# A change to a kernel

A Trainium2 kernel in raw Bass. Each change is traced through the code before it is run; then its result is given, and at the end why.

## The inputs

From the reference program:

~~~python
kernel_name = 'mk_conv_seq_d4_conv_nchw256_d85dd5'
~~~

The reference program's inputs, by name, type and shape:

~~~text
x: float32 [1, 256, 64, 64]
L0_conv_Wf: float32 [256, 256]
L0_conv_Wg: float32 [256, 256]
L0_conv_Wh: float32 [256, 256]
L0_conv_Wv: float32 [256, 256]
L0_conv_Wm: float32 [256, 256]
L1_conv_wq: float32 [32, 256]
L1_conv_bq: float32 [32]
L1_conv_wk: float32 [32, 256]
L1_conv_bk: float32 [32]
L1_conv_wv: float32 [256, 256]
L1_conv_bv: float32 [256]
L1_conv_gamma: float32 [1]
L2_conv_Wq: float32 [256, 256]
L2_conv_bq: float32 [256]
L2_conv_Wk: float32 [256, 256]
L2_conv_bk: float32 [256]
L2_conv_Wv: float32 [256, 256]
L2_conv_bv: float32 [256]
L2_conv_Wo: float32 [256, 256]
L2_conv_bo: float32 [256]
L3_conv_g_w: float32 [128, 256]
L3_conv_g_b: float32 [128]
L3_conv_theta_w: float32 [128, 256]
L3_conv_theta_b: float32 [128]
L3_conv_phi_w: float32 [128, 256]
L3_conv_phi_b: float32 [128]
L3_conv_W_w: float32 [256, 128]
L3_conv_W_b: float32 [256]
~~~

## The kernel

This version passes the check below.

~~~python
import concourse.bass as bass
from concourse import mybir
from contextlib import ExitStack
F32 = mybir.dt.float32
F32R = mybir.dt.float32r
ALU = mybir.AluOpType
ACT = mybir.ActivationFunctionType
AX = mybir.AxisListType
C, T, P = 256, 4096, 128
CH = C // P
LB = 512
NB = T // LB
NC = T // P
GRID = 16
RING = 8
STACK32 = dict(q_parts=((0, 0, 0), (0, 32, 1), (0, 64, 0)), k_parts=((0, 0, 0), (0, 32, 0), (0, 64, 1)),
               products=((0, 0, 96),), shift=(0, 96), shift_product=0, k_slots=1, q_slots=1)
STACK64 = dict(q_parts=((0, 0, 0), (0, 64, 1), (1, 0, 0)), k_parts=((0, 0, 0), (0, 64, 0), (1, 0, 1)),
               products=((0, 0, 128), (1, 1, 64)), shift=(1, 64), shift_product=1, k_slots=2, q_slots=2)
STACK128 = dict(q_parts=((0, 0, 0), (1, 0, 1)), k_parts=((0, 0, 0), (1, 0, 1)),
                products=((0, 0, 128), (0, 1, 128), (1, 0, 128)), shift=(2, 0), shift_product=None,
                k_slots=2, q_slots=2)
PE_GROUPS = (1, 3, 5, 7)
NOT_PE = tuple(c for c in range(NC) if c // 4 not in PE_GROUPS)
EVEN = tuple(range(0, NC, 2))
LAYERS = (
    dict(heads=8, dq=32, dv=32, scale=32 ** -0.5, pe_groups=PE_GROUPS, pool_chunks=NOT_PE, **STACK32),
    dict(heads=1, dq=32, dv=256, scale=1.0, pe_groups=(), pool_chunks=EVEN, **STACK32),
    dict(heads=4, dq=64, dv=64, scale=64 ** -0.5, pe_groups=(), pool_chunks=EVEN, **STACK64),
    dict(heads=1, dq=128, dv=128, scale=1.0, pe_groups=(), pool_chunks=EVEN, **STACK128),
)
B_L1_QK, B_L1_V, B_GAMMA, B_L2_Q, B_L2_K, B_L2_V, B_L2_O = 0, 1, 3, 4, 6, 8, 10
B_L3_Q, B_L3_K, B_L3_V, B_L3_O, B_ZERO, B_COLS = 12, 13, 14, 15, 17, 18
K_IDENT, K_ONES, K_SUM32, K_SUM64, K_COLS = 0, P, 2 * P, 2 * P + 32, 2 * P + 96
def wait_count(eng, sem, value):
    if isinstance(value, int) and value <= 0:
        return
    eng.wait_ge(sem, value)
class Memory:
    def __init__(self, nc, ctx):
        def sb(name, shape, dt=F32):
            return ctx.enter_context(nc.sbuf_tensor(name, shape, dt))
        self.x = sb("x", [P, CH, T])
        self.qk = sb("qk", [P, 27 * 1024], F32R)
        self.v = sb("v", [P, 8192])
        self.probs = sb("probs", [P, RING, LB])
        self.sums = sb("sums", [P, 2, 2, LB])
        self.total = sb("total", [P, LB])
        self.z = sb("z", [P, 2, LB])
        self.recip = sb("recip", [P, LB])
        self.bias = sb("bias", [P, B_COLS])
        self.const = sb("const", [P, K_COLS])
        self.rowmax = sb("rowmax", [P, 4, NB])
        self.negmax = sb("negmax", [P, 4])
        self.shift = sb("shift", [P, 4, 2])
        self.ones2 = sb("ones2", [2, P], F32R)
        self.psum = [ctx.enter_context(nc.psum_tensor(f"bank{i}", [P, 2, LB], F32)) for i in range(4)]
        def dram(name, shape, dt):
            return nc.dram_tensor(name, shape, dt, kind="Internal").ap()
        self.q_dram = dram("q_dram", (2, C, T), F32)
        self.k_dram = dram("k_dram", (2, C, T), F32)
        self.v_dram = dram("v_dram", (T, C), F32)
        self.z_dram = dram("z_dram", (C, T), F32)
    def bank(self, i):
        return self.psum[i // 2][:, i % 2, :]
def load_phase(nc, sem, m, x, bias, const):
    loaded = sem("inputs_loaded")
    with nc.Block() as block:
        @block.sync
        def _(sp):
            for half in range(CH):
                sp.dma_start(m.x[:, half, :], x[half * P:(half + 1) * P, :]).then_inc(loaded, 16)
            sp.dma_start(m.bias[:, :], bias).then_inc(loaded, 16)
            sp.dma_start(m.const[:, :], const).then_inc(loaded, 16)
            sp.wait_ge(loaded, 64)
def weights_view(m, cols):
    return m.probs[:, :, :].rearrange("p a b -> p (a b)")[:, 0:CH * cols].rearrange("p (k n) -> p k n", k=CH)
def passes(eng, trips, body):
    body(0)
    if trips > 1:
        with eng.Fori(1, trips) as trip:
            body(trip)
def project_phase(nc, sem, m, layer, w):
    cfg = LAYERS[layer]
    cols = w.shape[1]
    wt = weights_view(m, cols)
    hi = [m.qk[:, s * LB:(s + 1) * LB] for s in range(4)]
    lo = [m.qk[:, (4 + s) * LB:(5 + s) * LB] for s in range(4)]
    vs = [m.v[:, s * LB:(s + 1) * LB] for s in range(4)]
    w_loaded = sem(f"w_loaded{layer}")
    qk_done, hi_done, lo_done = sem(f"qk_done{layer}"), sem(f"hi_done{layer}"), sem(f"lo_done{layer}")
    v_done, v_copied = sem(f"v_done{layer}"), sem(f"v_copied{layer}")
    qk_stored = [sem(f"qk_stored{layer}_{s}") for s in range(4)]
    v_stored = [sem(f"v_stored{layer}_{s}") for s in range(4)]
    groups, rows = ((2, P), (1, 64), (4, P), (2, P))[layer]
    trips, body = ((1, 32), (2, 4), (4, 8), (4, 4))[layer]
    trip_px = body // groups * LB
    stores = (4, 4, 2, 2)[layer]
    v_trips, v_body = (4, 4) if layer == 0 else (1, NC)
    v_col = (2 * C, 64, 2 * C, C)[layer]
    v_n = LB if layer == 0 else cfg["heads"] * cfg["dv"]
    def bias_of(i):
        col = (B_ZERO, B_L1_QK, B_L2_Q + i % groups, B_L3_Q + i % groups)[layer]
        return m.bias[0:rows, col:col + 1]
    with nc.Block() as block:
        @block.tensor
        def _(pe):
            pe.wait_ge(w_loaded, 16 * CH)
            def qk_tiles(trip):
                for i in range(body):
                    wait_count(pe, lo_done, trip * body + i - 3)
                    for k in range(CH):
                        if layer == 0:
                            lhs, rhs = m.x[:, k, i * P:(i + 1) * P], wt[:, k, 0:LB]
                        else:
                            lhs = wt[:, k, i % groups * rows:(i % groups + 1) * rows]
                            rhs = m.x[:, k, bass.ds(trip * trip_px + i // groups * LB, LB)]
                        mm = nc.tensor.matmul(m.bank(i % 4)[0:rows, :], lhs, rhs, start=k == 0, stop=k == CH - 1)
                    mm.then_inc(qk_done, 1)
            def v_tiles(trip):
                for i in range(v_body):
                    wait_count(pe, v_copied, trip * v_body + i - 3)
                    for k in range(CH):
                        if layer == 0:
                            lhs = wt[:, k, v_col + i % CH * P:v_col + (i % CH + 1) * P]
                            rhs = m.x[:, k, bass.ds(trip * (2 * LB) + i // CH * LB, LB)]
                        else:
                            lhs, rhs = m.x[:, k, i * P:(i + 1) * P], wt[:, k, v_col:v_col + v_n]
                        mm = nc.tensor.matmul(m.bank(4 + i % 4)[:, 0:v_n], lhs, rhs, start=k == 0, stop=k == CH - 1)
                    mm.then_inc(v_done, 1)
            passes(pe, trips, qk_tiles)
            passes(pe, v_trips, v_tiles)
        @block.scalar
        def _(act):
            def round_hi(trip):
                for i in range(body):
                    act.wait_ge(qk_done, trip * body + i + 1)
                    wait_count(act, qk_stored[i % 4], (trip * (body // 4) + i // 4) * (16 * stores))
                    nc.scalar.activation(hi[i % 4][0:rows, :], m.bank(i % 4)[0:rows, :], ACT.Identity,
                                         bias=bias_of(i)).then_inc(hi_done, 1)
            passes(act, trips, round_hi)
        @block.vector
        def _(dve):
            def round_lo(trip):
                for i in range(body):
                    dve.wait_ge(hi_done, trip * body + i + 1)
                    nc.vector.scalar_tensor_tensor(out=lo[i % 4][0:rows, :], in0=m.bank(i % 4)[0:rows, :],
                                                   scalar=bias_of(i), in1=hi[i % 4][0:rows, :],
                                                   op0=ALU.add, op1=ALU.subtract).then_inc(lo_done, 1)
            def copy_v(trip):
                for i in range(v_body):
                    dve.wait_ge(v_done, trip * v_body + i + 1)
                    wait_count(dve, v_stored[i % 4], (trip * (v_body // 4) + i // 4) * 16)
                    nc.vector.tensor_copy(vs[i % 4][:, 0:v_n], m.bank(4 + i % 4)[:, 0:v_n]).then_inc(v_copied, 1)
            passes(dve, trips, round_lo)
            passes(dve, v_trips, copy_v)
        @block.sync
        def _(sp):
            for k in range(CH):
                sp.dma_start(wt[:, k, :], w[k * P:(k + 1) * P, :]).then_inc(w_loaded, 16)
            def store_qk(trip):
                for i in range(body):
                    sp.wait_ge(lo_done, trip * body + i + 1)
                    for part, tile in enumerate((hi[i % 4], lo[i % 4])):
                        if layer == 0:
                            at = (slice(i % 2 * P, (i % 2 + 1) * P), slice(i // 2 * C, (i // 2 + 1) * C))
                            moves = ((m.q_dram[part][at], tile[:, 0:C]), (m.k_dram[part][at], tile[:, C:2 * C]))
                        else:
                            px = bass.ds(trip * trip_px + i // groups * LB, LB)
                            if layer == 1:
                                moves = ((m.q_dram[part, 0:32, px], tile[0:32, :]), (m.k_dram[part, 0:32, px], tile[32:64, :]))
                            else:
                                g = i % groups
                                half = g % (groups // 2) * P
                                to = m.q_dram if g < groups // 2 else m.k_dram
                                moves = ((to[part, half:half + P, px], tile[:, :]),)
                        for dst, src in moves:
                            sp.dma_start(dst, src.bitcast(F32)).then_inc(qk_stored[i % 4], 16)
            v_tokens = m.v_dram.rearrange("(j h p) n -> h p j n", h=CH, p=P)
            def store_v(trip):
                for i in range(v_body):
                    sp.wait_ge(v_copied, trip * v_body + i + 1)
                    if layer == 0:
                        dst = v_tokens[i % CH][:, bass.ds(trip * 4 + i // CH * 2, 2), :]
                        src = vs[i % 4].rearrange("p (j n) -> p j n", j=2)
                    else:
                        dst, src = m.v_dram[i * P:(i + 1) * P, 0:v_n], vs[i % 4][:, 0:v_n]
                    sp.dma_start(dst, src).then_inc(v_stored[i % 4], 16)
            passes(sp, trips, store_qk)
            passes(sp, v_trips, store_v)
            for s in range(4):
                sp.wait_ge(qk_stored[s], trips * (body // 4) * 16 * stores)
                sp.wait_ge(v_stored[s], v_trips * (v_body // 4) * 16)
def attention_phase(nc, sem, m, layer):
    cfg = LAYERS[layer]
    H, dq, dv, products = cfg["heads"], cfg["dq"], cfg["dv"], cfg["products"]
    ks, qs = cfg["k_slots"], cfg["q_slots"]
    U = H * NB
    NT, per_row = 4 * T // LB, T // LB
    accs = -(-dv // P)
    width = min(dv, P)
    col_tiles = P // width
    shift_slot, shift_row = cfg["shift"]
    b_slots = max(qs, shift_slot + 1)
    n_q, n_k = len(cfg["q_parts"]), len(cfg["k_parts"])
    pool_chunks = cfg["pool_chunks"]
    pe_groups = cfg["pe_groups"]
    vec_chunks = tuple(c for c in range(NC) if c not in pool_chunks and c // 4 not in pe_groups)
    n_pool, n_vec = len(pool_chunks) - 1, max(len(vec_chunks) - 1, 0)
    group = col_tiles
    groups = NC // group
    FOLD_TILE, FOLD_AT = 13, 12
    fold_bank, shift_bank = m.bank(FOLD_TILE % 3), m.bank(3 + NC % 3)
    tiles_at = [[k for k in range(NT) if k * 29 // NT == c] for c in range(NC)]
    vec_at = [[j for j in range(n_vec) if min(vec_chunks[j + 1] + 2, NC - 1) == c] for c in range(NC)]
    at = 0
    def take(n):
        nonlocal at
        at += n
        return m.qk[:, at - n:at]
    k_still = take(ks * T).rearrange("p (s n) -> p s n", s=ks)
    k_move = take(2 * ks * T) if H > 1 else None
    q_still = take(qs * LB).rearrange("p (s n) -> p s n", s=qs)
    q_move = take(2 * b_slots * LB)
    v_head = m.v[:, 0:NC * dv].rearrange("p (c d) -> p c d", c=NC)
    rounded = m.shift[:, :, :].bitcast(F32R)
    def score_bank(c):
        return m.bank(3 + c % 3)
    def sum_step(chunks, engine, j):
        early, whole = m.sums[:, engine, 0, :], m.sums[:, engine, 1, :]
        n_early = len([c for c in chunks[1:] if c < FOLD_AT])
        before = m.probs[:, chunks[0] % RING, :] if j == 0 else early if j <= n_early else whole
        return early if j < n_early else whole, before, m.probs[:, chunks[j + 1] % RING, :]
    def moving_q(u, slot, r0, r1):
        return q_move[r0:r1, bass.ds(u % 2 * (b_slots * LB) + slot * LB, LB)]
    def moving_k(b, slot, rows, col):
        if H == 1:
            return k_still[0:rows, slot, col:col + LB]
        return k_move[0:rows, bass.ds(b // NB % 2 * (ks * T) + slot * T + col, LB)]
    def max_bank(k):
        return m.bank((k if k < FOLD_TILE else k + 1) % 3)
    pe_sum = m.bank(7)
    acc = [m.bank(6), m.bank(7)][0:accs]
    s = {n: sem(f"{n}{layer}") for n in (
        "ones_ready", "max_ready", "max_taken", "max_chained", "shift_ready", "shift_moved", "shift_copied",
        "scores_ready", "probs_ready", "values_done", "values_copied", "pool_summed", "vec_summed",
        "totals", "den_ready", "den_copied", "inverted", "z_ready", "z_stored", "k_moving_in", "q_moving_in")}
    q_still_in = [sem(f"q_still_in{layer}_{t}") for t in range(4)]
    k_still_in = [sem(f"k_still_in{layer}_{t}") for t in range(4)]
    v_in = [sem(f"v_in{layer}_{t}") for t in range(4)]
    def units(eng, unit):
        unit(0, True, False)
        with eng.Fori(1, U - 1) as u:
            unit(u, False, False)
        unit(U - 1, False, True)
    with nc.Block() as block:
        @block.tensor
        def _(pe):
            def max_tile(b, k):
                t, part = k // per_row, k % per_row
                if k == 0:
                    if H > 1:
                        pe.wait_ge(s["k_moving_in"], (b // NB + 1) * (16 * n_k))
                    elif isinstance(b, int) and b == 0:
                        for piece in range(4):
                            pe.wait_ge(k_still_in[piece], 16 * n_k)
                if part == 0:
                    pe.wait_ge(q_still_in[t], (b + 1) * (16 * n_q))
                if k == FOLD_TILE + 2:
                    wait_count(pe, s["den_copied"], b - 1)
                else:
                    wait_count(pe, s["max_taken"], b * NT + k - (1 if k in (FOLD_TILE, FOLD_TILE + 1) else 2))
                for i, (sk, sq, rows) in enumerate(products):
                    mm = nc.tensor.matmul(max_bank(k), q_still[0:rows, sq, t * P:(t + 1) * P],
                                          moving_k(b, sk, rows, part * LB), start=i == 0, stop=i == len(products) - 1)
                mm.then_inc(s["max_ready"], 1)
            def shift_rows(b):
                pe.wait_ge(s["shift_ready"], b + 1)
                wait_count(pe, s["probs_ready"], b * NC - 2)
                for t in range(4):
                    mm = nc.tensor.matmul(shift_bank[0:2, t * P:(t + 1) * P], m.shift[:, t, :],
                                          m.const[:, K_IDENT:K_IDENT + P], start=True, stop=True)
                mm.then_inc(s["shift_moved"], 1)
            def scores(u, c):
                if c == 0:
                    pe.wait_ge(s["shift_copied"], u + 1)
                    pe.wait_ge(s["q_moving_in"], (u + 1) * (16 * n_q))
                if c % 8 == 0:
                    pe.wait_ge(k_still_in[c // 8], (u // NB + 1) * (16 * n_k))
                if c != 2:
                    wait_count(pe, s["probs_ready"], u * NC + (c - 1 if c < 2 else c - 2))
                out = score_bank(c)
                for i, (sk, sq, rows) in enumerate(products):
                    rows += 2 * (i == cfg["shift_product"])
                    last = i == len(products) - 1 and cfg["shift_product"] is not None
                    mm = nc.tensor.matmul(out, k_still[0:rows, sk, c * P:(c + 1) * P], moving_q(u, sq, 0, rows),
                                          start=i == 0, stop=last)
                if cfg["shift_product"] is None:
                    mm = nc.tensor.matmul(out, m.ones2[:, :], moving_q(u, shift_slot, 0, 2), start=False, stop=True)
                mm.then_inc(s["scores_ready"], 1)
            def values(u, g):
                pe.wait_ge(s["probs_ready"], u * NC + group * (g + 1))
                if g == 0:
                    wait_count(pe, s["values_copied"], u)
                if g * group % 8 == 0:
                    pe.wait_ge(v_in[g * group // 8], (u // NB + 1) * 16)
                for c in range(group * g, group * (g + 1)):
                    r = c % group * width
                    for a in range(accs):
                        mm = nc.tensor.matmul(acc[a][r:r + width, :], v_head[:, c, a * P:a * P + width],
                                              m.probs[:, c % RING, :], start=c < group, stop=c >= NC - group)
                if g in pe_groups:
                    for c in range(group * g, group * (g + 1)):
                        r = c % group * width
                        mm = nc.tensor.matmul(pe_sum[r:r + width, :], m.const[:, K_SUM32:K_SUM32 + width],
                                              m.probs[:, c % RING, :], start=g == pe_groups[0], stop=g == pe_groups[-1])
                mm.then_inc(s["values_done"], 1)
            def denominators(u):
                pe.wait_ge(s["totals"], u + 1)
                pe.wait_ge(s["values_copied"], u + 1)
                if not (isinstance(u, int) and u >= U - 2):
                    pe.wait_ge(s["max_taken"], (u + 2) * NT + FOLD_TILE - 2)
                mm = nc.tensor.matmul(fold_bank[0:width, :], m.const[:, K_ONES:K_ONES + width], m.total[:, :],
                                      start=True, stop=True)
                if col_tiles > 1:
                    k = K_SUM32 if width == 32 else K_SUM64
                    mm = nc.tensor.matmul(fold_bank[width:2 * width, :], m.const[:, k:k + width], m.z[:, 0, :],
                                          start=True, stop=True)
                mm.then_inc(s["den_ready"], 1)
            def unit(u, first, last):
                for c in range(NC):
                    scores(u, c)
                    if not last:
                        for k in tiles_at[c]:
                            if k == FOLD_TILE and not first:
                                denominators(u - 1)
                            max_tile(u + 1, k)
                    elif c == FOLD_AT:
                        denominators(u - 1)
                    if c == NC - 1 and not last:
                        shift_rows(u + 1)
                    if (c + 1) % group == 0:
                        g = c // group
                        if g > 0:
                            values(u, g - 1)
                        elif not first:
                            values(u - 1, groups - 1)
            pe.wait_ge(s["ones_ready"], 1)
            for k in range(NT):
                max_tile(0, k)
            shift_rows(0)
            units(pe, unit)
            values(U - 1, groups - 1)
            denominators(U - 1)
        @block.scalar
        def _(act):
            def copy_shift(u):
                act.wait_ge(s["shift_moved"], u + 1)
                nc.scalar.activation(moving_q(u, shift_slot, shift_row, shift_row + 2), shift_bank[0:2, :],
                                     ACT.Copy).then_inc(s["shift_copied"], 1)
            def free_probs(u, c):
                if c % group == 0:
                    wait_count(act, s["values_done"], u * groups + (c - RING) // group + 1)
                before = c - RING
                uu = u if before >= 0 else u - 1
                before %= NC
                if before in pool_chunks:
                    wait_count(act, s["pool_summed"], uu * n_pool + max(pool_chunks.index(before), 1))
                elif before in vec_chunks:
                    wait_count(act, s["vec_summed"], uu * n_vec + max(vec_chunks.index(before), 1))
            def copy_values(u):
                act.wait_ge(s["values_done"], (u + 1) * groups)
                wait_count(act, s["z_stored"], u * (16 * accs))
                for a in range(accs):
                    op = nc.scalar.activation(m.z[:, a, :], acc[a], ACT.Copy)
                if pe_groups:
                    wait_count(act, s["totals"], u)
                    op = nc.scalar.activation(m.sums[:, 1, 1, :], pe_sum, ACT.Copy)
                op.then_inc(s["values_copied"], 1)
            def copy_denominators(u):
                act.wait_ge(s["den_ready"], u + 1)
                wait_count(act, s["z_ready"], u)
                op = nc.scalar.activation(m.recip[0:width, :], fold_bank[0:width, :], ACT.Copy)
                if col_tiles > 1:
                    op = nc.scalar.activation(m.z[0:width, 0, :], fold_bank[width:2 * width, :], ACT.Copy)
                op.then_inc(s["den_copied"], 1)
            def store_z(u):
                act.wait_ge(s["z_ready"], u + 1)
                for a in range(accs):
                    act.dma_start(m.z_dram[bass.ds(u // NB * dv + a * P, width), bass.ds(u % NB * LB, LB)],
                                  m.z[0:width, a, :]).then_inc(s["z_stored"], 16)
            def unit(u, first, last):
                for c in range(NC):
                    act.wait_ge(s["scores_ready"], u * NC + c + 1)
                    free_probs(u, c)
                    nc.scalar.activation(m.probs[:, c % RING, :], score_bank(c), ACT.Exp,
                                         scale=cfg["scale"]).then_inc(s["probs_ready"], 1)
                    if c == group - 1 and not first:
                        copy_values(u - 1)
                    if c == FOLD_AT and not first:
                        copy_denominators(u - 1)
                    if c == 24 and not first:
                        store_z(u - 1)
                if not last:
                    copy_shift(u + 1)
            copy_shift(0)
            units(act, unit)
            copy_values(U - 1)
            copy_denominators(U - 1)
            store_z(U - 1)
            act.wait_ge(s["z_stored"], U * 16 * accs)
        @block.vector
        def _(dve):
            def take_max(b, k):
                dve.wait_ge(s["max_ready"], b * NT + k + 1)
                if k == 0:
                    wait_count(dve, s["shift_ready"], b)
                nc.vector.reduce_max(m.rowmax[:, k // per_row, k % per_row:k % per_row + 1], max_bank(k),
                                     AX.X).then_inc(s["max_taken"], 1)
            def make_shift(b):
                dve.wait_ge(s["max_taken"], (b + 1) * NT)
                nc.vector.reduce_max(m.negmax[:, :], m.rowmax[:, :, :], AX.X).then_inc(s["max_chained"], 1)
                dve.wait_ge(s["max_chained"], b * 2 + 1)
                wait_count(dve, s["shift_moved"], b)
                nc.vector.tensor_scalar(rounded[:, :, 0], m.negmax[:, :], -1.0, None,
                                        ALU.mult).then_inc(s["max_chained"], 1)
                dve.wait_ge(s["max_chained"], b * 2 + 2)
                nc.vector.scalar_tensor_tensor(out=rounded[:, :, 1], in0=m.negmax[:, :], scalar=-1.0,
                                               in1=m.shift[:, :, 0], op0=ALU.mult,
                                               op1=ALU.subtract).then_inc(s["shift_ready"], 1)
            def add(u, j):
                out, before, tile_in = sum_step(vec_chunks, 1, j)
                dve.wait_ge(s["probs_ready"], u * NC + vec_chunks[j + 1] + 1)
                wait_count(dve, s["vec_summed"], u * n_vec + j)
                wait_count(dve, s["totals"], u if vec_chunks[j + 1] >= FOLD_AT else 0)
                nc.vector.tensor_tensor(out, before, tile_in, ALU.add).then_inc(s["vec_summed"], 1)
            def invert(u, piece):
                dve.wait_ge(s["den_copied"], u + 1)
                part = m.recip[0:width, piece * P:(piece + 1) * P]
                nc.vector.reciprocal(part, part).then_inc(s["inverted"], 1)
            def unit(u, first, last):
                for c in range(NC):
                    if not last:
                        for k in tiles_at[c]:
                            take_max(u + 1, k)
                            if k == NT - 1:
                                make_shift(u + 1)
                    for j in vec_at[c]:
                        add(u, j)
                    if FOLD_AT + 2 <= c < FOLD_AT + 6 and not first:
                        invert(u - 1, c - FOLD_AT - 2)
            for k in range(NT):
                take_max(0, k)
            make_shift(0)
            units(dve, unit)
            for piece in range(4):
                invert(U - 1, piece)
        @block.gpsimd
        def _(pool):
            if cfg["shift_product"] is None:
                nc.gpsimd.memset(m.ones2[:, :].bitcast(F32), 1.0).then_inc(s["ones_ready"], 1)
            else:
                nc.gpsimd.memset(k_still[shift_row:shift_row + 2, shift_slot, :].bitcast(F32), 1.0).then_inc(s["ones_ready"], 1)
            def add(u, j):
                out, before, tile_in = sum_step(pool_chunks, 0, j)
                pool.wait_ge(s["probs_ready"], u * NC + pool_chunks[j + 1] + 1)
                wait_count(pool, s["pool_summed"], u * n_pool + j)
                if pool_chunks[j + 1] >= FOLD_AT:
                    wait_count(pool, s["totals"], u)
                nc.gpsimd.tensor_tensor(out, before, tile_in, ALU.add).then_inc(s["pool_summed"], 1)
            def add_engines(u):
                pool.wait_ge(s["pool_summed"], (u + 1) * n_pool)
                if pe_groups:
                    pool.wait_ge(s["values_copied"], u + 1)
                else:
                    pool.wait_ge(s["vec_summed"], (u + 1) * n_vec)
                wait_count(pool, s["den_ready"], u)
                nc.gpsimd.tensor_tensor(m.total[:, :], m.sums[:, 0, 1, :], m.sums[:, 1, 1, :],
                                        ALU.add).then_inc(s["totals"], 1)
            def normalise(u):
                pool.wait_ge(s["inverted"], 4 * (u + 1))
                for a in range(accs):
                    op = nc.gpsimd.tensor_tensor(m.z[0:width, a, :], m.z[0:width, a, :], m.recip[0:width, :], ALU.mult)
                op.then_inc(s["z_ready"], 1)
            def unit(u, first, last):
                for j in range(n_pool):
                    if not first:
                        if pool_chunks[j] <= 5 < pool_chunks[j + 1]:
                            add_engines(u - 1)
                        if pool_chunks[j] <= FOLD_AT + 6 < pool_chunks[j + 1]:
                            normalise(u - 1)
                    add(u, j)
            units(pool, unit)
            add_engines(U - 1)
            normalise(U - 1)
        @block.sync
        def _(sp):
            def load_q(dst, part, b, first_token, n, done):
                sp.dma_start(dst.bitcast(F32), m.q_dram[part, bass.ds(b // NB * dq, dq),
                                           bass.ds(b % NB * LB + first_token, n)]).then_inc(done, 16)
            def load_q_still(b, t):
                wait_count(sp, s["max_ready"], (b - 1) * NT + (t + 1) * per_row)
                for slot, r, part in cfg["q_parts"]:
                    load_q(q_still[r:r + dq, slot, t * P:(t + 1) * P], part, b, t * P, P, q_still_in[t])
            def load_q_moving(b):
                wait_count(sp, s["scores_ready"], (b - 1) * NC + 1)
                for slot, r, part in cfg["q_parts"]:
                    load_q(moving_q(b, slot, r, r + dq), part, b, 0, LB, s["q_moving_in"])
            def load_k_moving(h):
                wait_count(sp, s["max_ready"], (h - 1) * (NB * NT) + 1)
                for slot, r, part in cfg["k_parts"]:
                    sp.dma_start(k_move[r:r + dq, bass.ds(h % 2 * (ks * T) + slot * T, T)].bitcast(F32),
                                 m.k_dram[part, bass.ds(h * dq, dq), :]).then_inc(s["k_moving_in"], 16)
            def load_piece(h, t):
                wait_count(sp, s["values_done"], h * (NB * groups) + ((t + 1) * (groups // 4) - groups))
                for slot, r, part in cfg["k_parts"]:
                    sp.dma_start(k_still[r:r + dq, slot, t * 8 * P:(t + 1) * 8 * P].bitcast(F32),
                                 m.k_dram[part, bass.ds(h * dq, dq), t * 8 * P:(t + 1) * 8 * P]).then_inc(k_still_in[t], 16)
                src = m.v_dram.rearrange("(c p) d -> p c d", p=P)[:, t * 8:(t + 1) * 8, bass.ds(h * dv, dv)]
                sp.dma_start(v_head[:, t * 8:(t + 1) * 8, :], src).then_inc(v_in[t], 16)
            def unit(u, moving, still, next_head):
                if moving:
                    load_q_moving(u + 1)
                for t in range(4):
                    if still:
                        load_q_still(u + 2, t)
                    if next_head is not None:
                        load_piece(next_head, t)
            for t in range(4):
                load_q_still(0, t)
            if H > 1:
                load_k_moving(0)
            for t in range(4):
                load_piece(0, t)
            load_q_moving(0)
            for t in range(4):
                load_q_still(1, t)
            if H > 1:
                with sp.Fori(0, H - 1) as h:
                    load_k_moving(h + 1)
                    with sp.Fori(0, NB - 1) as n:
                        unit(h * NB + n, True, True, None)
                    unit(h * NB + NB - 1, True, True, h + 1)
            with sp.Fori((H - 1) * NB, U - 2) as u:
                unit(u, True, True, None)
            unit(U - 2, True, False, None)
def finish_phase(nc, sem, m, layer, w, out):
    wt = None
    if w is not None:
        kh = w.shape[0] // P
        wt = m.probs[:, :, :].rearrange("p a b -> p (a b)")[:, 0:kh * w.shape[1]].rearrange("p (k n) -> p k n", k=kh)
    zh = 1 if layer == 3 else CH
    z_in = [m.v[:, i * 2 * LB:(i + 1) * 2 * LB].rearrange("p (k n) -> p k n", k=2) for i in range(2)]
    y = [m.v[:, (i + 2) * 2 * LB:(i + 3) * 2 * LB].rearrange("p (k n) -> p k n", k=2) for i in range(2)]
    w_in, z_loaded = sem(f"fw_in{layer}"), [sem(f"z_loaded{layer}_{i}") for i in range(2)]
    mixed, y_ready = sem(f"mixed{layer}"), sem(f"y_ready{layer}")
    z_used = mixed if layer == 0 else y_ready
    conv_done, x_done, stored = sem(f"conv_done{layer}"), sem(f"x_done{layer}"), sem(f"stored{layer}")
    mix_w, conv_w = (0, C) if layer == 0 else (None, 0)
    def block_of(pair, i):
        return pair * 2 + i
    def x_of(n):
        if layer == 0:
            return [m.x[:, k, :].rearrange("p (c j) -> p j c", j=GRID)[:, bass.ds(n * 2, 2), :] for k in range(CH)]
        return [m.x[:, k, bass.ds(n * LB, LB)] for k in range(CH)]
    with nc.Block() as block:
        @block.sync
        def _(sp):
            if w is not None:
                for k in range(kh):
                    sp.dma_start(wt[:, k, :], w[k * P:(k + 1) * P, :]).then_inc(w_in, 16)
            def pair(p):
                for i in range(2):
                    n = block_of(p, i)
                    wait_count(sp, z_used, n - 1)
                    for k in range(zh):
                        sp.dma_start(z_in[i][:, k, :], m.z_dram[k * P:(k + 1) * P, bass.ds(n * LB, LB)]).then_inc(z_loaded[i], 16)
            passes(sp, NB // 2, pair)
            if layer == 3:
                for n in range(NB):
                    sp.wait_ge(x_done, n + 1)
                    sp.dma_start(out.rearrange("(k p) n -> p k n", p=P)[:, :, n * LB:(n + 1) * LB],
                                 m.x[:, :, n * LB:(n + 1) * LB]).then_inc(stored, 16)
                sp.wait_ge(stored, 16 * NB)
        if layer != 1:
            @block.tensor
            def _(pe):
                pe.wait_ge(w_in, 16 * kh)
                def pair(p):
                    for i in range(2):
                        n = block_of(p, i)
                        if layer == 0:
                            pe.wait_ge(z_loaded[i], (p + 1) * (16 * zh))
                            wait_count(pe, y_ready, n - 1)
                            for o in range(CH):
                                for k in range(CH):
                                    mm = nc.tensor.matmul(m.psum[2 * i][:, o, :], wt[:, k, mix_w + o * P:mix_w + (o + 1) * P],
                                                          z_in[i][:, k, :], start=k == 0, stop=k == CH - 1)
                            mm.then_inc(mixed, 1)
                        pe.wait_ge(y_ready, n + 1)
                        wait_count(pe, x_done, n - 1)
                        for o in range(CH):
                            for k in range(zh):
                                mm = nc.tensor.matmul(m.psum[2 * i + 1][:, o, :], wt[:, k, conv_w + o * P:conv_w + (o + 1) * P],
                                                      y[i][:, k, :], start=k == 0, stop=k == zh - 1)
                        mm.then_inc(conv_done, 1)
                passes(pe, NB // 2, pair)
            @block.scalar
            def _(act):
                def pair(p):
                    for i in range(2):
                        n = block_of(p, i)
                        wait_count(act, conv_done, n - 1)
                        if layer == 0:
                            act.wait_ge(mixed, n + 1)
                            op = nc.scalar.activation(y[i], m.psum[2 * i][:, :, :], ACT.Copy)
                            op.then_inc(y_ready, 1)
                        else:
                            act.wait_ge(z_loaded[i], (p + 1) * (16 * zh))
                            col = {2: B_L2_V, 3: B_L3_V}[layer]
                            for k in range(zh):
                                op = nc.scalar.activation(y[i][:, k, :], z_in[i][:, k, :], ACT.Identity,
                                                          bias=m.bias[:, col + k:col + k + 1])
                            op.then_inc(y_ready, 1)
                passes(act, NB // 2, pair)
        @block.vector
        def _(dve):
            def pair(p):
                for i in range(2):
                    n = block_of(p, i)
                    if layer == 1:
                        dve.wait_ge(z_loaded[i], (p + 1) * (16 * zh))
                        wait_count(dve, x_done, n - 1)
                        for k in range(CH):
                            op = nc.vector.tensor_scalar(y[i][:, k, :], z_in[i][:, k, :], m.bias[:, B_L1_V + k:B_L1_V + k + 1],
                                                         m.bias[:, B_GAMMA:B_GAMMA + 1], ALU.add, ALU.mult)
                        op.then_inc(y_ready, 1)
                        dve.wait_ge(y_ready, n + 1)
                    else:
                        dve.wait_ge(conv_done, n + 1)
                    for k, xk in enumerate(x_of(n)):
                        if layer == 0:
                            op = nc.vector.tensor_tensor(xk, m.psum[2 * i + 1][:, k, :].rearrange("p (j c) -> p j c", j=2),
                                                         xk, ALU.add)
                        elif layer == 1:
                            op = nc.vector.tensor_tensor(xk, y[i][:, k, :], xk, ALU.add)
                        else:
                            col = {2: B_L2_O, 3: B_L3_O}[layer] + k
                            op = nc.vector.scalar_tensor_tensor(out=xk, in0=m.psum[2 * i + 1][:, k, :],
                                                                scalar=m.bias[:, col:col + 1], in1=xk,
                                                                op0=ALU.add, op1=ALU.add)
                    op.then_inc(x_done, 1)
            passes(dve, NB // 2, pair)
def build(nc, x, bias, const, proj0, proj1, proj2, proj3, fin0, fin2, fin3, out):
    with ExitStack() as ctx:
        m = Memory(nc, ctx)
        held = []
        def sem(name):
            held.append(nc.alloc_semaphore(name=name))
            return held[-1]
        load_phase(nc, sem, m, x, bias, const)
        for layer, (proj, fin) in enumerate(((proj0, fin0), (proj1, None), (proj2, fin2), (proj3, fin3))):
            project_phase(nc, sem, m, layer, proj)
            attention_phase(nc, sem, m, layer)
            finish_phase(nc, sem, m, layer, fin, out)
            nc.clear_and_free_semaphores(held)
            nc.all_engine_barrier()
            held.clear()
def _bias_table(np, i):
    table = np.zeros((P, B_COLS), np.float32)
    table[0:32, B_L1_QK] = i["L1_conv_bk"]
    table[32:64, B_L1_QK] = i["L1_conv_bq"]
    table[:, B_GAMMA] = i["L1_conv_gamma"][0]
    for col, name in ((B_L1_V, "L1_conv_bv"), (B_L2_Q, "L2_conv_bq"), (B_L2_K, "L2_conv_bk"), (B_L2_V, "L2_conv_bv"),
                      (B_L2_O, "L2_conv_bo"), (B_L3_O, "L3_conv_W_b")):
        table[:, col:col + 2] = i[name].reshape(2, P).T
    for col, name in ((B_L3_Q, "L3_conv_theta_b"), (B_L3_K, "L3_conv_phi_b"), (B_L3_V, "L3_conv_g_b")):
        table[:, col] = i[name]
    return table
def _const_table(np):
    eye = np.eye(P, dtype=np.float32)
    sum32 = np.tile(np.eye(32, dtype=np.float32), (4, 1))
    sum64 = np.tile(np.eye(64, dtype=np.float32), (2, 1))
    return np.concatenate([eye, np.ones((P, P), np.float32), sum32, sum64], axis=1)
def kernel(**inputs):
    import numpy as np
    import concourse.bacc as bacc
    from concourse.bass_utils import run_bass_kernel_spmd
    i = {k: np.asarray(v) for k, v in inputs.items()}
    def side_by_side(*names):
        return np.ascontiguousarray(np.concatenate([i[n].T for n in names], axis=1))
    arrays = {
        "x": np.ascontiguousarray(i["x"].reshape(C, T)),
        "bias": _bias_table(np, i),
        "const": _const_table(np),
        "proj0": side_by_side("L0_conv_Wf", "L0_conv_Wg", "L0_conv_Wh"),
        "proj1": side_by_side("L1_conv_wk", "L1_conv_wq", "L1_conv_wv"),
        "proj2": side_by_side("L2_conv_Wq", "L2_conv_Wk", "L2_conv_Wv"),
        "proj3": side_by_side("L3_conv_theta_w", "L3_conv_phi_w", "L3_conv_g_w"),
        "fin0": side_by_side("L0_conv_Wm", "L0_conv_Wv"),
        "fin2": side_by_side("L2_conv_Wo"),
        "fin3": side_by_side("L3_conv_W_w"),
    }
    nc = bacc.Bacc("TRN2", target_bir_lowering=False, num_devices=1)
    args = {n: nc.dram_tensor(f"in_{n}", a.shape, F32, kind="ExternalInput").ap() for n, a in arrays.items()}
    out = nc.dram_tensor("out_x", (C, T), F32, kind="ExternalOutput").ap()
    build(nc, out=out, **args)
    r = run_bass_kernel_spmd(nc, [{f"in_{n}": a for n, a in arrays.items()}], core_ids=[0])
    return r.results[0]["out_x"].reshape(1, C, 64, 64)
~~~

## The check

Each version is built for the chip and then run in the instruction-level simulator with its race detector on. The run must end, and the outputs must be finite and agree with the reference within bounds. A version can fail by a data race, a semaphore race, a deadlock, NaN or inf, wrong values, a read of memory that it has not written, or a refusal by the build. The simulator fills memory that was never written with NaN and refuses most reads of bytes that still belong to an earlier tile. The race detector takes semaphore waits and drains, with what follows from them, as order. Queue order serves between TensorE's matmuls and transposes, except in the row-tile case below; on another engine it does not order a compute instruction's write after an earlier compute instruction's read, whatever the distance. It also counts as data races, when nothing orders them, two engines on one PSUM bank and 32-partition quadrant, reads included; two matmuls from different row tiles of one tiling mode into one bank and quadrant; and two Pool instructions in which different Q7 cores both read or both write the same 16 partitions, the cores being counted from each operand's start partition. A wait on an engine's compute instruction covers its earlier compute instructions. Most reads of SBUF or PSUM bytes last written under another tensor's name are refused, padding included.

## Change 1, to the kernel above

~~~diff
--- before.py
+++ after.py
@@ -209,7 +209,9 @@
     n_pool, n_vec = len(pool_chunks) - 1, max(len(vec_chunks) - 1, 0)
     group = col_tiles
     groups = NC // group
-    FOLD_TILE, FOLD_AT = 13, 12
+    FOLD_TILE, FOLD_AT, INVERT_AT = 13, 12, (14, 17, 20, 23)
+    ADD_AT = 7
+    copy_at = {1: 0, 2: 2, 4: 4}[group]
     fold_bank, shift_bank = m.bank(FOLD_TILE % 3), m.bank(3 + NC % 3)
     tiles_at = [[k for k in range(NT) if k * 29 // NT == c] for c in range(NC)]
     vec_at = [[j for j in range(n_vec) if min(vec_chunks[j + 1] + 2, NC - 1) == c] for c in range(NC)]
@@ -243,7 +245,7 @@
     acc = [m.bank(6), m.bank(7)][0:accs]
     s = {n: sem(f"{n}{layer}") for n in (
         "ones_ready", "max_ready", "max_taken", "max_chained", "shift_ready", "shift_moved", "shift_copied",
-        "scores_ready", "probs_ready", "values_done", "values_copied", "pool_summed", "vec_summed",
+        "scores_ready", "probs_ready", "values_done", "values_copied", "pe_summed", "sum_copied", "pool_summed", "vec_summed",
         "totals", "den_ready", "den_copied", "inverted", "z_ready", "z_stored", "k_moving_in", "q_moving_in")}
     q_still_in = [sem(f"q_still_in{layer}_{t}") for t in range(4)]
     k_still_in = [sem(f"k_still_in{layer}_{t}") for t in range(4)]
@@ -309,12 +311,15 @@
                     for a in range(accs):
                         mm = nc.tensor.matmul(acc[a][r:r + width, :], v_head[:, c, a * P:a * P + width],
                                               m.probs[:, c % RING, :], start=c < group, stop=c >= NC - group)
-                if g in pe_groups:
-                    for c in range(group * g, group * (g + 1)):
-                        r = c % group * width
-                        mm = nc.tensor.matmul(pe_sum[r:r + width, :], m.const[:, K_SUM32:K_SUM32 + width],
-                                              m.probs[:, c % RING, :], start=g == pe_groups[0], stop=g == pe_groups[-1])
                 mm.then_inc(s["values_done"], 1)
+            def sum_probs(u, g):
+                if g == pe_groups[0]:
+                    wait_count(pe, s["sum_copied"], u)
+                for c in range(group * g, group * (g + 1)):
+                    r = c % group * width
+                    mm = nc.tensor.matmul(pe_sum[r:r + width, :], m.const[:, K_SUM32:K_SUM32 + width],
+                                          m.probs[:, c % RING, :], start=g == pe_groups[0], stop=g == pe_groups[-1])
+                mm.then_inc(s["pe_summed"], 1)
             def denominators(u):
                 pe.wait_ge(s["totals"], u + 1)
                 pe.wait_ge(s["values_copied"], u + 1)
@@ -329,7 +334,8 @@
                 mm.then_inc(s["den_ready"], 1)
             def unit(u, first, last):
                 for c in range(NC):
-                    scores(u, c)
+                    if c > 0:
+                        scores(u, c)
                     if not last:
                         for k in tiles_at[c]:
                             if k == FOLD_TILE and not first:
@@ -337,6 +343,8 @@
                             max_tile(u + 1, k)
                     elif c == FOLD_AT:
                         denominators(u - 1)
+                    if c == 0:
+                        scores(u, c)
                     if c == NC - 1 and not last:
                         shift_rows(u + 1)
                     if (c + 1) % group == 0:
@@ -345,12 +353,20 @@
                             values(u, g - 1)
                         elif not first:
                             values(u - 1, groups - 1)
+                    if c % 4 == 1 and c > 5 and c // 4 - 2 in pe_groups:
+                        sum_probs(u, c // 4 - 2)
+                    if c in (1, 5) and c // 4 + 6 in pe_groups and not first:
+                        sum_probs(u - 1, c // 4 + 6)
             pe.wait_ge(s["ones_ready"], 1)
             for k in range(NT):
                 max_tile(0, k)
             shift_rows(0)
             units(pe, unit)
+            if pe_groups and pe_groups[-2] == 6:
+                sum_probs(U - 1, 6)
             values(U - 1, groups - 1)
+            if pe_groups and pe_groups[-1] == 7:
+                sum_probs(U - 1, 7)
             denominators(U - 1)
         @block.scalar
         def _(act):
@@ -366,17 +382,20 @@
                 before %= NC
                 if before in pool_chunks:
                     wait_count(act, s["pool_summed"], uu * n_pool + max(pool_chunks.index(before), 1))
-                elif before in vec_chunks:
+                elif before // 4 in pe_groups:
+                    wait_count(act, s["pe_summed"], uu * len(pe_groups) + pe_groups.index(before // 4) + 1)
+                else:
                     wait_count(act, s["vec_summed"], uu * n_vec + max(vec_chunks.index(before), 1))
             def copy_values(u):
                 act.wait_ge(s["values_done"], (u + 1) * groups)
                 wait_count(act, s["z_stored"], u * (16 * accs))
                 for a in range(accs):
                     op = nc.scalar.activation(m.z[:, a, :], acc[a], ACT.Copy)
-                if pe_groups:
-                    wait_count(act, s["totals"], u)
-                    op = nc.scalar.activation(m.sums[:, 1, 1, :], pe_sum, ACT.Copy)
                 op.then_inc(s["values_copied"], 1)
+            def copy_sum(u):
+                act.wait_ge(s["pe_summed"], (u + 1) * len(pe_groups))
+                wait_count(act, s["totals"], u)
+                nc.scalar.activation(m.sums[:, 1, 1, :], pe_sum, ACT.Copy).then_inc(s["sum_copied"], 1)
             def copy_denominators(u):
                 act.wait_ge(s["den_ready"], u + 1)
                 wait_count(act, s["z_ready"], u)
@@ -395,17 +414,21 @@
                     free_probs(u, c)
                     nc.scalar.activation(m.probs[:, c % RING, :], score_bank(c), ACT.Exp,
                                          scale=cfg["scale"]).then_inc(s["probs_ready"], 1)
-                    if c == group - 1 and not first:
+                    if c == copy_at and not first:
                         copy_values(u - 1)
+                    if c == 6 and pe_groups and not first:
+                        copy_sum(u - 1)
                     if c == FOLD_AT and not first:
                         copy_denominators(u - 1)
-                    if c == 24 and not first:
+                    if c == 30 and not first:
                         store_z(u - 1)
                 if not last:
                     copy_shift(u + 1)
             copy_shift(0)
             units(act, unit)
             copy_values(U - 1)
+            if pe_groups:
+                copy_sum(U - 1)
             copy_denominators(U - 1)
             store_z(U - 1)
             act.wait_ge(s["z_stored"], U * 16 * accs)
@@ -447,8 +470,8 @@
                                 make_shift(u + 1)
                     for j in vec_at[c]:
                         add(u, j)
-                    if FOLD_AT + 2 <= c < FOLD_AT + 6 and not first:
-                        invert(u - 1, c - FOLD_AT - 2)
+                    if c in INVERT_AT and not first:
+                        invert(u - 1, INVERT_AT.index(c))
             for k in range(NT):
                 take_max(0, k)
             make_shift(0)
@@ -471,7 +494,7 @@
             def add_engines(u):
                 pool.wait_ge(s["pool_summed"], (u + 1) * n_pool)
                 if pe_groups:
-                    pool.wait_ge(s["values_copied"], u + 1)
+                    pool.wait_ge(s["sum_copied"], u + 1)
                 else:
                     pool.wait_ge(s["vec_summed"], (u + 1) * n_vec)
                 wait_count(pool, s["den_ready"], u)
@@ -485,9 +508,9 @@
             def unit(u, first, last):
                 for j in range(n_pool):
                     if not first:
-                        if pool_chunks[j] <= 5 < pool_chunks[j + 1]:
+                        if pool_chunks[j] <= ADD_AT < pool_chunks[j + 1]:
                             add_engines(u - 1)
-                        if pool_chunks[j] <= FOLD_AT + 6 < pool_chunks[j + 1]:
+                        if pool_chunks[j] <= 24 < pool_chunks[j + 1]:
                             normalise(u - 1)
                     add(u, j)
             units(pool, unit)
~~~

### Trace

1. Hunks in order.
 - Constants: `INVERT_AT = (14,17,20,23)`, `ADD_AT = 7`, `copy_at` = 0, 2 or 4 for group 1, 2 or 4.
 - Semaphores: `pe_summed` and `sum_copied` are added.
 - `values` loses the `pe_sum` matmuls (bank 7). A new `sum_probs(u, g)` issues them, waits `sum_copied` at its first group, and increments `pe_summed`.
 - PE `unit`: `scores(u, 0)` moves behind the max tiles of c = 0. `sum_probs` is called at the end of some c, and two guarded calls enter the tail.
 - Activation: `free_probs` waits `pe_summed` for PE groups. `copy_values` loses the `pe_sum` copy, and `copy_sum` at c = 6 takes it. `copy_values` moves to `copy_at`, and `store_z` moves from c = 24 to c = 30.
 - Vector: the inversions spread to c = 14, 17, 20, 23.
 - Pool: `add_engines` waits `sum_copied`. It sits at `ADD_AT`, and `normalise` sits at 24.

2. Constants for layer 0. `width` is 32, so `group` is 4 and `groups` is 8. `pe_groups` is (1,3,5,7), and `pool_chunks` is 0-3, 8-11, 16-19, 24-27. `vec_chunks` is empty, `n_pool` is 15, NT is 32 and NC is 32. All indices exist: `copy_at` has keys 1, 2 and 4, and `pe_groups.index` is called only after a membership test.

3. Can moving `scores(u, 0)` stall? `tiles_at[0]` holds k = 0 and 1 (29//32 = 0, while 58//32 = 1). `max_tile(u+1, 0)` waits `q_still_in[0]`, whose load was issued in SP's unit u-1 behind `scores_ready >= (u-1)*NC + 1`. It does not need `scores(u, 0)`. The `max_taken` counts concern tiles of unit u, already reduced. Bank 3 is freed by `probs_ready >= u*NC - 1`, which covers chunk 30. No cycle arises here.

4. Moved `copy_values`, group 4. `values(u-1, 7)` is issued at PE c = 3. The copy follows Exp(4), which needs only `scores(u, 4)` and step 5's sum. `values(u, 0)` at c = 7 waits `values_copied >= u`. For group 2 the copy at 2 lies between PE c = 1 and c = 3. For group 1 the copy at 0 lies between c = 0 and c = 1. The order holds.

5. `sum_probs(u-1, 7)`. `c in (1, 5) and c // 4 + 6 in pe_groups`: c = 1 gives 6 (no) and c = 5 gives 7 (yes). Exp(u, 4) reuses slot 4, which held chunk 28, and waits `pe_summed >= (u-1)*4 + 4`. PE reaches c = 5 with `scores(u, 5)` waiting `probs_ready >= u*32 + 3`, which is chunks 0..2, so Exp(4) is not needed. The sum reads chunks that `values(u-1, 7)` already waited for on the same queue. `copy_sum(u-1)` after Exp(6) then finds its count.

6. `sum_probs(u, 1)`. The condition is `c % 4 == 1 and c > 5 and c // 4 - 2 in pe_groups`. At c = 9 it gives 0, which is not in the tuple. At c = 13 it gives 1, so group 1 (chunks 4-7) is summed at the end of PE c = 13. Groups 3 and 5 follow at c = 21 and c = 29.
 Activation needs that sum early: at c = 12, `before` is 4 and 4 // 4 = 1, so `wait_count(act, s["pe_summed"], uu * len(pe_groups) + pe_groups.index(before // 4) + 1)` asks for u*4 + 1 before Exp(u, 12). Does PE reach the end of c = 13 without Exp(12)?

7. PE's path through c = 13. `scores(u, 13)` waits `probs_ready >= u*32 + 11`, chunks 0..10, which is met. Next come the max tiles: k = 15 gives 15*29 = 435 and 435 // 32 = 13, so `max_tile(u+1, 15)` is issued at c = 13. FOLD_TILE + 2 is 15, so this tile takes the other branch: `wait_count(pe, s["den_copied"], b - 1)` with b - 1 = u.
 In unit 0 the value is 0 and no wait is emitted, so unit 0 passes c = 13.

8. Unit u = 1, the first trip of the loop. `max_tile(2, 15)` waits `den_copied >= 1`. Only `copy_denominators` increments that semaphore. Its first call is `copy_denominators(0)`, in Activation's unit 1 under `if c == FOLD_AT and not first`, after `free_probs(1, 12)` and Exp(1, 12).
 `free_probs(1, 12)` waits `pe_summed >= 5`. Increments so far: groups 1, 3 and 5 in unit 0 (c = 13, 21, 29) make 3, and group 7 at unit 1 c = 5 makes 4. The fifth is `sum_probs(1, 1)`, which stands in PE's program after the max tiles of c = 13.
 So PE waits for `den_copied`, behind Exp(12), and Activation waits for `pe_summed`, behind `max_tile(2, 15)`. Both engines run their waits in program order, so the cycle is closed.

9. Could another instruction supply either count? `pe_summed` has one increment, in `sum_probs`, and the tail calls come after all units. `den_copied` has one increment. Did the old code close this? There the sums were inside `values`; `values(u, 1)` was issued at PE c = 11 and `free_probs` asked only for `values_done`, so Exp(12) was released before c = 13. The cycle is therefore new.

10. Does an earlier fault come first? `denominators(0)` at PE c = 11 waits `totals >= 1`. `add_engines(0)` runs before `add(1, 3)` (3 <= 7 < 8) and needs `sum_copied >= 1`, given after Exp(6), so it proceeds. `sum_probs(1, 1)` would need `sum_copied >= 1`, also met.
 Bank 7 is read by `copy_sum` only after `pe_summed`, and is restarted only after `sum_copied`. `m.sums[:, 1, 1, :]` is rewritten only after `totals`. Slot reuse for chunks 0-3 waits on `pool_summed`, and `values_done` is waited at every c that is a multiple of 4. No unordered pair is found up to unit 1, c = 13.

11. Remaining moves. `INVERT_AT` ends at 23 before `normalise` at 24 and `store_z` at 30. For layers 1-3, `ADD_AT = 7` places `add_engines` before chunk 8, while the `totals` waits of the adds start at chunk 12. These orders are consistent, but layer 0 stops before them.

12. Weighing: one fault is found, and it holds on every schedule. In layer 0, unit 1, TensorE should stop at `max_tile(2, 15)` and ScalarE at `free_probs(1, 12)`. The forecast is a deadlock.

Verdict before the run: it deadlocks (chance of passing: 3 in 100).

### Result

The version deadlocked.

~~~text
DeadlockException: Deadlock detected!
simulate(): machine quiescent with 25 timeline(s) still parked — deadlock:
  Core 0: PE waits for ACT, ACT waits for PE.
  The program has branches, so an instruction said to be still to come may never run.
  Core 0: PE is stuck at I-1169 (Matmult, kernel.py:276): den_copied0 (Sem132) is 0 and must be >= 1. ACT I-1730 (Activation, kernel.py:404) would add 1, but comes 3 instructions after I-1726, where ACT is stuck; 2 more instructions would add to it.
  Core 0: ACT is stuck at I-1726 (Activation, kernel.py:415): pe_summed0 (Sem126) is 4 and must be >= 5. PE I-1074 (Matmult, kernel.py:320) ad
~~~

## Trying a fix

Step 8 found this fault. PE at `den_copied0` (0, must be >= 1) is `max_tile(2, 15)`; ACT at `pe_summed0` (4, must be >= 5) is `free_probs(1, 12)`. Group 1 must be summed before c = 13's tiles; one call slot earlier supplies that.

~~~diff
--- before.py
+++ after.py
@@ -354,5 +354,5 @@
                         elif not first:
                             values(u - 1, groups - 1)
-                    if c % 4 == 1 and c > 5 and c // 4 - 2 in pe_groups:
+                    if c % 4 == 0 and c > 5 and c // 4 - 2 in pe_groups:
                         sum_probs(u, c // 4 - 2)
                     if c in (1, 5) and c // 4 + 6 in pe_groups and not first:
~~~

Groups 1, 3 and 5 are now summed at the end of c = 12, 20 and 28, so the fifth `pe_summed` precedes `max_tile(2, 15)`. Their probabilities were already awaited by `values` at c = 11, 19 and 27, and `sum_copied` follows Exp(6). Counts per unit stay four, and group 7 keeps c = 5. The remaining risk is a fault hidden behind this stop, in the moved copies or in layers 1 to 3; none was found there. Chance of passing: 88 in 100.

The patched version passed the check.

The run confirms the deadlock cured and bears out the forecast; the patched version was not run on a chip. The patch cures the fault and gives up one chunk of the delay for groups 1, 3 and 5. "Group 1 must be summed before c = 13's tiles" is too strong: by the code, calling `copy_denominators` before Exp(12) would break the cycle as well.

## Why change 1 failed

The deciding rule comes from the code: each engine's waits stand in program order, so a count cannot come from an instruction behind a wait that depends on it. A chip would hang too, an unsatisfiable set of semaphore waits in the words of the Trainium skill's page on hangs. Before the change the sums sat inside `values`, and `values_done` was the one count that `free_probs` asked for at these slots.

The trace in hindsight. The forecast was right, by the real cause; steps 6 to 8 decided it, and they hold. One step has false words: step 4 says Exp(4) "needs only `scores(u, 4)` and step 5's sum"; `free_probs` at c = 4 also waits `values_done` >= u*8, since 4 is a multiple of `group`. PE supplies that at c = 3, so nothing changes. The result agrees with step 10: no earlier stop is reported. The moves in step 11 that lie past the stop were not reached in the failing run; the patched version keeps them and passed. No step rested on left-out lines.

To carry over. When work that releases a buffer slot is moved later in one engine's program, list the waits now standing before its increment, and check that none needs an instruction the other engine places behind the slot's wait.
